# A change to a kernel

A Trainium2 kernel in raw Bass. Each change is traced through the code before it is run; then its result is given, and at the end why.

## The inputs

From the reference program:

~~~python
kernel_name = 'mk_macaron_d1_jaxref_r2_a7ff87'
~~~

The reference program's inputs, by name, type and shape:

~~~text
L0_attn_x: float32 [1, 4096, 1024]
L0_attn_W_in: float32 [2048, 1024]
L0_attn_conv_w: float32 [1024, 4]
L0_attn_conv_b: float32 [1024]
L0_attn_W_xproj: float32 [96, 1024]
L0_attn_W_dt: float32 [1024, 64]
L0_attn_b_dt: float32 [1024]
L0_attn_A_log: float32 [1024, 16]
L0_attn_Dskip: float32 [1024]
L0_attn_W_out: float32 [1024, 1024]
L0_ffn_weight: float32 [1024, 1024]
L0_ffn_bias: float32 [1024]
~~~

## The kernel

This version passes the check below. Parts that the changes do not touch are left out, as marked.

~~~python
from contextlib import ExitStack
import concourse.bass as bass
from concourse import mybir
ALU = mybir.AluOpType
ACT = mybir.ActivationFunctionType
AX_X = mybir.AxisListType.X
F32 = mybir.dt.float32
F16 = mybir.dt.float16
I32 = mybir.dt.int32
RADD = bass.bass_isa.ReduceOp.add
RABSMAX = bass.bass_isa.ReduceOp.absmax
P = 128
L, D = 4096, 1024
NS = 16
R = 64
G = D // P
HALF = 512
T1 = 512
C1 = L // T1
TT1 = T1 // P
T2 = 256
C2 = L // T2
TT2 = T2 // P
XS = 512.0
WS = 8192.0
YS = 16.0
EXPONENT = 0x7F800000
TINY = 1e-30
EPS = 1e-5
EPS_FFN = 1e-10
ROUND = 1.5 * 2.0 ** 23
def wait(eng, sem, count):
    if isinstance(count, int) and count <= 0:
        return
    eng.wait_ge(sem, count)
def wait_alone(eng, sem, count):
    if not isinstance(count, int):
        eng.wait_ge(sem, 1)
    wait(eng, sem, count)
# ... lines 40 to 50 left out
def row_scale(pool, nc, vn, minus_half, sn, ready, chain, done, used, k):
    wait(pool, ready, k + 1)
    wait(pool, used, k)
    nc.gpsimd.tensor_tensor(sn[:, 0:1], vn[:, 0:1], minus_half, ALU.pow).then_inc(chain, 1)
    wait(pool, chain, k + 1)
    nc.gpsimd.tensor_tensor(sn[:, 1:2], vn[:, 1:2], sn[:, 0:1], ALU.mult).then_inc(done, 1)
def first_pass(nc, sem, ins, tern, wu_all, consts, ident, split_dram, dram):
    with ExitStack() as ctx:
        def sb(name, shape, dt=F32):
            return ctx.enter_context(nc.sbuf_tensor(name, shape, dt))
# ... lines 61 to 69 left out
        x1 = [sb(f"x1_{i}", [P, D]) for i in range(2)]
# ... lines 71 to 101 left out
        def bank(name, shape=(P, HALF)):
            return ctx.enter_context(nc.psum_tensor(name, list(shape), F32))
# ... lines 104 to 140 left out
        NU = len(units) // 2
        def last(k):
            return isinstance(k, int) and k + 1 >= L // P
        def s_units(j, phase, kinds="xycd"):
            before = sum(per_phase[j][:phase]) + sum(sum(n) for n in per_phase[:j])
            return [(v, *units[v]) for v in range(before, before + per_phase[j][phase]) if units[v][0] in kinds]
        def s_units_before(j, phase):
            if phase:
                return s_units(j, phase - 1, "d")
            return s_units(j - 1, 3, "d") if j else []
        def unit_at(d, kind, g):
            v = units.index((kind, g))
            return v % 2, d * NU + v // 2 + 1
        def turned(k, f_on):
            if isinstance(k, int):
                return 0 < k <= L // P
            return f_on
        def had_u(i, j):
            before = i if j else i - 1
            return not isinstance(i, int) or 0 <= before < C1
        ITEMS, PER_STEP = 24, 3
        def w_items(i, j):
            if not isinstance(i, int) or i > 0:
                return []
            first = ((i + 1) * TT1 + j) * PER_STEP
            return [(t, t // 8, t % 4, t % 8 >= 4) for t in range(first, first + PER_STEP)]
        def drive(eng, step, prologue=None):
            if prologue:
                prologue()
            for j in range(TT1):
                step(-1, 1, j, True, False, False)
            for j in range(TT1):
                step(0, 0, j, True, True, False)
            for i in range(1, C1 - 1):
                for j in range(TT1):
                    step(i, i % 2, j, True, True, True)
            for j in range(TT1):
                step(C1 - 1, (C1 - 1) % 2, j, False, True, True)
            for j in range(TT1):
                step(C1, C1 % 2, j, False, False, True)
        with nc.Block() as block:
            @block.sync
            def _(sp):
# ... lines 184 to 189 left out
                def load_x(k, b, row):
                    wait_alone(sp, xn_done[0], k - 1)
                    wait_alone(sp, xb_done, k - 1)
                    sp.dma_start(xin[b][:], ins["x"][bass.ds(row, P), :]).then_inc(x_loaded[b], 16)
                sources = [ins["W_in"].rearrange("(k p) m -> p k m", p=P)[:, :, 0:D],
                           ins["W_in"].rearrange("(k p) m -> p k m", p=P)[:, :, D:2 * D],
                           ins["W_out"].rearrange("(k p) m -> p k m", p=P)]
                def load_w(t):
                    if t < ITEMS:
                        wait(sp, w_item_done, t - 2)
                        sp.dma_start(w_stage[t % 3].rearrange("p (k m) -> p k m", k=2),
                                     sources[t // 8][:, 2 * (t % 4):2 * (t % 4) + 2, :]).then_inc(w_loaded[t % 3], 16)
                def store_w(t, m, q):
                    wait(sp, w_item_done, t + 1)
                    sp.dma_start(split_dram[m - 1].rearrange("p (a k m) -> p a k m", a=2, k=G)[:, :, 2 * q:2 * q + 2, :],
                                 w_parts[t % 2]).then_inc(parts_stored[t % 2], 16)
# ... lines 206 to 238 left out
                def step(i, par, j, f_on, u_on, s_on):
# ... lines 240 to 253 left out
                    if k == 2:
                        sp.wait_ge(const_done, 1)
                        sp.dma_start(dram["hb"], half_bias[:]).then_inc(hb_stored, 16)
                    if f_on:
                        wait_alone(sp, x1_done, k * 2 + 2)
                        sp.dma_start(dram["x1"][bass.ds(k * P, P), :], x1[j % 2][:]).then_inc(x1_stored[j % 2], 16)
                        if not last(k + 1):
                            load_x(k + 2, j % 2, k * P + 2 * P)
# ... lines 262 to 275 left out
            def _(pool):
                def prologue():
                    nc.gpsimd.memset(minus_half, -0.5).then_inc(ident_step, 1)
                    nc.gpsimd.memset(ident[:], 0.0).then_inc(ident_step, 1)
                    pool.wait_ge(ident_step, 2)
                    nc.gpsimd.affine_select(out=ident[:], in_=ident[:], compare_op=ALU.not_equal, fill=1.0, base=0,
                                            pattern=[[-1, P]], channel_multiplier=1).then_inc(ident_step, 1)
                    row_scale(pool, nc, vn[0], minus_half, sn[0], stats_ready[0], pow_done[0], scale_ready[0],
                              xn_done[0], 0)
                    over_partitions(3, RADD)
                def over_partitions(m, op):
                    pool.wait_ge(part_done, (m + 1) % 4 + 1)
                    nc.gpsimd.partition_all_reduce(whole[:, m, 1:2], whole[:, m, 0:1], P, op).then_inc(whole_done, 1)
                def s_work(d, dpar, j, phase):
                    for v, kind, g in s_units_before(j, phase):
                        q = d * G + g
                        wait(pool, dt_done, q + 1)
                        wait(pool, dt_stored[g % 2], (d * (G // 2) + g // 2) * 32)
                        nc.gpsimd.tensor_tensor(dtu[g % 2], dt[g % 2][:], u[dpar][:, g, :], ALU.mult).then_inc(dtu_done, 1)
                def step(i, par, j, f_on, u_on, s_on):
                    k = (i + 1) * TT1 + j
                    if f_on:
                        wait(pool, x_loaded[j % 2], ((i + 1) * 2 + j // 2 + 1) * 16)
                        wait(pool, x1_stored[j % 2], ((i + 1) * 2 + j // 2) * 16)
                        wait(pool, xn_done[1], k - 1)
                        if isinstance(k, int) and k == 0:
                            pool.wait_ge(const_done, 1)
                        nc.gpsimd.tensor_tensor(x1[j % 2][:], xin[j % 2][:], half_bias[:], ALU.add).then_inc(xb_done, 1)
                        if not last(k):
                            row_scale(pool, nc, vn[0], minus_half, sn[0], stats_ready[0], pow_done[0],
                                      scale_ready[0], xn_done[0], k + 1)
                    if f_on:
                        row_scale(pool, nc, vn[1], minus_half, sn[1], stats_ready[1], pow_done[1],
                                  scale_ready[1], xn_done[1], k)
                    for t, m, q, split in w_items(i, j):
                        if t % 8 == 3:
                            over_partitions(m, RABSMAX)
                    if s_on:
                        for phase in range(4):
                            s_work(i - 1, 1 - par, j, phase)
                drive(pool, step, prologue)
            @block.scalar
            def _(act):
                def normalise(n, src, k):
                    wait(act, scale_ready[n], k + 1)
                    wait(act, tr_full[n][1], k)
                    nc.scalar.activation(xn[n][:], src, ACT.Identity, bias=sn[n][:, 1:2],
                                         scale=sn[n][:, 0:1]).then_inc(xn_done[n], 1)
                def high(n, k, dst, b):
                    wait(act, tr_full[n][b], k + 1)
                    nc.scalar.activation(dst, p_tr[b][:].rearrange("p (g t) -> p g t", g=4), ACT.Copy).then_inc(hi_done[n][b], 1)
                def u_work(i, g):
                    q = i * G + g
                    wait(act, u_full, q + 1)
                    wait(act, conv_done, q - 1)
                    nc.scalar.activation(up[g % 2][:, 3:3 + T1], p_u[g % 2][:], ACT.Copy,
                                         scale=consts["u_scale"]).then_inc(up_done, 1)
                def silu(i, par, g):
                    q = i * G + g
                    wait(act, conv_done, q + 1)
                    if g == 0:
                        wait(act, dtu_done, (i - 1) * G)
                        b, m = unit_at(i - 2, "y", G - 1)
                        wait(act, s_full[b], m)
                    nc.scalar.activation(u[par][:, g, :], acc[g % 2][:], ACT.Silu).then_inc(silu_done, 1)
                def s_work(d, j, phase):
                    for v, kind, g in s_units(j, phase, "xd"):
# ... lines 343 to 348 left out
                        if kind == "d":
# ... lines 350 to 359 left out
                            wait(act, s_free[v % 2], d * NU + v // 2 + 1)
                            nc.scalar.activation(ex[g % 2], ex[g % 2], ACT.Exp, scale=-1.0).then_inc(exp_done, 1)
                            wait(act, exp_done, q + 1)
                            nc.scalar.activation(lg[g % 2], ex[g % 2], ACT.Ln, bias=1.0).then_inc(ln_done, 1)
# ... lines 364 to 374 left out
                def w_high(i, j, which):
                    for t, m, q, split in w_items(i, j)[which]:
                        if split:
                            act.wait_ge(factor_done, m + 1)
                            act.wait_ge(w_loaded[t % 3], (t // 3 + 1) * 16)
                            if m:
                                wait(act, parts_stored[t % 2], 16 * (((m - 1) * 4 + q) // 2))
                            hi = w_parts[t % 2][:, 0] if m else wu[0][:, 2 * q:2 * q + 2, :]
                            nc.scalar.activation(hi, w_stage[t % 3].rearrange("p (k m) -> p k m", k=2), ACT.Copy,
                                                 scale=tmp[:, m, 2:3]).then_inc(w_hi_done, 1)
# ... lines 385 to 421 left out
            def _(dve):
                def low(n, k, src_hi, dst, b):
                    wait(dve, hi_done[n][b], k + 1)
                    nc.vector.tensor_tensor(dst, p_tr[b][:].rearrange("p (g t) -> p g t", g=4), src_hi,
                                            ALU.subtract).then_inc(tr_split[n][b], 1)
# ... lines 427 to 443 left out
                def s_work(d, dpar, j, phase):
                    for v, kind, g in s_units(j, phase, "cy") + s_units_before(j, phase):
# ... lines 446 to 461 left out
                        if kind == "d":
# ... lines 463 to 472 left out
                            wait(dve, dt_stored[g % 2], (d * (G // 2) + g // 2) * 32)
                            nc.vector.tensor_tensor(dt[g % 2][:], res[:], rel[g % 2], ALU.add).then_inc(dt_done, 1)
                steps = [0]
                def link(ins_):
                    steps[0] += 1
                    ins_.then_inc(w_small, 1)
                    dve.wait_ge(w_small, steps[0])
                def over_quarters(m, n, op):
                    link(nc.vector.tensor_reduce(whole[:, m, 0:1], part[:, m, 0:n], AX_X, op))
                    nc.vector.memset(small[:, 42:43], 0.0).then_inc(part_done, 1)
# ... lines 483 to 496 left out
                    nc.vector.tensor_scalar(consts["ffn_scale"], tmp[:, 3, 0:1], 0.5 / XS, None, ALU.mult)
# ... lines 498 to 641 left out
                def prologue():
                    pe.wait_ge(ident_step, 3)
                    turn(0, 0)
# ... lines 645 to 669 left out
def second_pass(nc, sem, ins, tern, consts, ident, split_dram, dram, out):
    with ExitStack() as ctx:
        def sb(name, shape, dt=F32):
            return ctx.enter_context(nc.sbuf_tensor(name, shape, dt))
        wz = sb("wz", [P, 2, G, D], F16)
        wo = sb("wo", [P, 2, G, D], F16)
        neg_a = sb("neg_a", [P, G, NS])
        carry = sb("carry", [P, NS, G])
        edge_dt = sb("edge_dt", [P, 1, G])
        factor = [sb(f"carry_factor{i}", [P, NS, G]) for i in range(2)]
        dt = sb("dt_", [P, G, T2])
        dtu = [sb(f"dtu_{k}", [P, G // 2, T2]) for k in range(3)]
        ct = [sb(f"ct_{i}", [P, TT2, NS]) for i in range(2)]
        NB = 2
        bb = [sb(f"bb{i}", [P, NB, T2]) for i in range(2)]
        dbu = [sb(f"dbu{i}", [P, G, T2]) for i in range(2)]
        h = [sb(f"h{i}", [P, G, T2]) for i in range(2)]
        y = [[sb(f"y{i}{t}", [P, D]) for t in range(TT2)] for i in range(2)]
        xz = sb("xz_2", [P, 2, G, T2], F16)
        x1 = [sb(f"x1_2{t}", [P, D]) for t in range(TT2)]
        q = [sb(f"q{i}", [P, HALF]) for i in range(2 * TT2)]
        tokt = sb("tokt", [P, 2, G, P], F16)
        minus_ident = sb("minus_ident", [P, P], F16)
        xn = sb("xn_2", [P, D])
        o = [sb(f"o{i}", [P, HALF]) for i in range(2)]
        y2 = sb("y2", [P, D])
        part = [sb(f"y_part{i}", [P, D]) for i in range(3)]
        small = sb("small2", [P, 48])
        stats, mv, vn, sn = small[:, 0:12], small[:, 12:14], small[:, 14:16], small[:, 16:18]
        gs = [small[:, 20 + 8 * t:28 + 8 * t] for t in range(TT2)]
        def banks(name, n, shape=(P, HALF)):
            return [ctx.enter_context(nc.psum_tensor(f"{name}{i}", list(shape), F32)) for i in range(n)]
        p_da = banks("p_da", 2)
        p_ht = banks("p_ht", TT2, (P, D))
        p_g = banks("p_g", 2)
        const_loaded, a_done = (sem(n) for n in ("const_loaded2", "a_done"))
        w_loaded = [sem("wz_loaded"), sem("wo_loaded")]
        carry_set, da_zeroed, product_done = sem("carry_set"), sem("da_zeroed"), sem("product_done")
        edge_loaded, edge_arg, edge_done = sem("edge_loaded"), sem("edge_arg"), sem("edge_done")
        dt_loaded = [sem(f"dt2_pair_loaded{p}") for p in range(G // 2)]
        dtu_loaded = [sem(f"dtu2_half_loaded{k}") for k in range(3)]
        ct_loaded = [sem(f"ct2_loaded{i}") for i in range(2)]
        y_summed, y2_summed = [sem(f"y{i}_part_summed") for i in range(2)], sem("y2_part_summed")
        y_loaded = [sem(f"y2_loaded{i}") for i in range(2)]
        b_loaded = [sem(f"b2_loaded{i}") for i in range(2)]
        xz_loaded = sem("xz2_loaded")
        x1_loaded = [sem(f"x1_2_loaded{t}") for t in range(TT2)]
        da_done, dbu_done, scan_done, carry_done = (sem(n) for n in ("da_done", "dbu_done", "scan_done", "carry_done"))
        ht_full = [sem(f"ht_full{t}") for t in range(TT2)]
        y_added = [sem(f"y_added{t}") for t in range(TT2)]
        g_full = [sem(f"g_full{i}") for i in range(2)]
        g_free = [sem(f"g_free{i}") for i in range(2)]
        th_done, gate_done = sem("th_done"), sem("gate_done")
        tok_chain, tok_scale, y_scaled, hi_done = (sem(n) for n in ("tok_chain", "tok_scale", "y_scaled", "hi2_done"))
        abs_summed = sem("y_abs_summed")
        minus_set, hi_taken = sem("minus_ident_set"), sem("hi2_taken")
        ln_chain, stats_ready, pow_done, scale_ready, xn_done = (
            sem(n) for n in ("ln2_chain", "stats2_ready", "pow2_done", "scale2_ready", "xn2_done"))
        xb_done = [sem(f"x1_bias_added{t}") for t in range(TT2)]
        o_stored = [sem(f"o_stored{i}") for i in range(2)]
        FFN = {0: [("n", 1, 0), ("n", 1, 1)], 1: [("f", 1, 0)], 2: [("f", 1, 1)]}
        OUT = {4: [("t", 0, 0), ("t", 0, 1)], 5: [("o", 0, 0)], 6: [("o", 0, 1)], 7: [("t", 1, 0), ("t", 1, 1)],
               8: [("o", 1, 0)], 9: [("o", 1, 1)], 10: [("n", 0, 0), ("n", 0, 1)], 13: [("f", 0, 0)],
               14: [("f", 0, 1)]}
        ZED = {3: [("z", 0, 0)], 11: [("z", 1, 0)], 12: [("z", 1, 1)], 15: [("z", 0, 1)]}
        Z_NTH = {(0, 0): 0, (1, 0): 1, (1, 1): 2, (0, 1): 3}
        HALVES = {("t", 0): 0, ("t", 1): 2, ("n", 0): 4, ("n", 1): 6}
        def halves_before(i, n):
            return [(j, kind, t) for on, j, kind, t in
                    ((flags(i)[1] and n == 5, i, "t", 0), (flags(i)[1] and n == 8, i, "t", 1),
                     (flags(i)[1] and n == 11, i, "n", 0), (flags(i)[0] and n == 1, i - 1, "n", 1)) if on]
        PARTED = tuple(range(1, NS))
        Y2_FIRST, MERGE = 2, NS
        Y_SUM, Y2_SUM = (1, 3, 5, 7, 9, 11, 13, MERGE, 15), (4, 6, 8, 10, 12, 14)
        SUMMED = tuple(n for n in PARTED if n != Y2_FIRST)
        def summed(c, n):
            if n in Y_SUM:
                return y_summed[c % 2], (c // 2 * len(Y_SUM) + Y_SUM.index(n) + 1) * 16
            return y2_summed, (c * len(Y2_SUM) + Y2_SUM.index(n) + 1) * 16
        def part_of(c, n):
            return c * len(SUMMED) + SUMMED.index(n)
        def flags(i):
            if isinstance(i, int):
                return 2 <= i, 1 <= i <= C2, i < C2
            return True, True, True
        def sequence(i):
            return [(n, *unit) for n in range(NS) for on, table in zip(flags(i), (FFN, OUT, ZED)) if on
                    for unit in table.get(n, [])]
        def base(i):
            if isinstance(i, int) and i < 2:
                return i * 2
            if isinstance(i, int) and i == C2 + 1:
                return base(C2) + 8
            return (i - 2) * 10 + 10
        def place(i, kind, t, x):
            j = i + 1 if (kind, t) == ("n", 1) else i
            at = [u[1:] for u in sequence(j)].index((kind, t, x))
            return at % 2, base(j) + at // 2
        def more(i):
            return not (isinstance(i, int) and i >= C2 - 1)
        def edge(i):
            return not (isinstance(i, int) and i + 2 >= C2)
        def drive(eng, body, prologue):
            prologue()
            for i in range(C2 + 2):
                body(i, i % 2)
        with nc.Block() as block:
            @block.sync
            def _(sp):
                def load_scan(c, par):
                    for t in range(TT2):
                        wait(sp, y_added[t], (c - 1) * NS)
                    with nc.allow_non_contiguous_dma(reason="64 bytes a token"):
                        sp.dma_start(ct[par][:], dram["ct"][bass.ds(c * T2, T2), :].rearrange("(t p) n -> p t n", p=P)
                                     ).then_inc(ct_loaded[par], 16)
                def load_dtu(c, f):
                    k = 2 * c + f
                    if k >= 3:
                        wait(sp, product_done, ((k - 3) // 2 * NS + NS - 1) * 2 + (k - 3) % 2 + 1)
                    sp.dma_start(dtu[k % 3][:], dram["dtu"][bass.ds(c, 1), :, 4 * f:4 * f + 4].rearrange(
                        "c p g t -> p (c g) t")).then_inc(dtu_loaded[k % 3], 16)
                def load_dt(c, p):
                    if not (isinstance(c, int) and c == 0):
                        wait_alone(sp, da_done, (c - 1) * (NS * 4) + (NS - 1) * 4 + p + 1)
                    sp.dma_start(dt[:, 2 * p:2 * p + 2, :], dram["dt"][bass.ds(c, 1), :, 2 * p:2 * p + 2].rearrange(
                        "c p g t -> p (c g) t")).then_inc(dt_loaded[p], 16)
                def load_y(c, par):
                    if not (isinstance(c, int) and c < 2):
                        b, m = place(c - 1, "t", 1, 1)
                        wait_alone(sp, g_full[b], m + 1)
                    for t in range(TT2):
                        sp.dma_start(y[par][t][:], dram["y0"][bass.ds(c * T2 + t * P, P), :]).then_inc(y_loaded[par], 16)
                def load_b(c, n):
                    wait_alone(sp, dbu_done, c * NS + n - NB)
                    s = n // NB % 2
                    sp.dma_start(bb[s][:].rearrange("p n t -> p (n t)"),
                                 dram["b"].rearrange("c n t -> c (n t)")[bass.ds(c, 1), n * T2:(n + NB) * T2]
                                 .to_broadcast([P, NB * T2])).then_inc(b_loaded[s], 16)
                def load_xz(c):
                    if not (isinstance(c, int) and c == 0):
                        b, m = place(c - 1, "z", 0, 1)
                        wait_alone(sp, g_full[b], m + 1)
                    for a in range(2):
                        sp.dma_start(xz[:, a].rearrange("p k t -> p (k t)"),
                                     dram["xz"][bass.ds(c, 1), a].rearrange("c p n -> p (c n)")).then_inc(xz_loaded, 16)
                def load_x1(c, t):
                    if c:
                        for x in range(2):
                            b, m = place(c + t, "f", t, x)
                            wait(sp, g_free[b], m + 1)
                    sp.dma_start(x1[t][:], dram["x1"][bass.ds(c * T2 + t * P, P), :]).then_inc(x1_loaded[t], 16)
                def load_edge(c):
                    wait_alone(sp, edge_arg, c - 1)
                    if not (isinstance(c, int) and c < 2):
                        sp.wait_ge(edge_arg, 1)
                    with nc.allow_non_contiguous_dma(reason="a column"):
                        sp.dma_start(edge_dt[:, 0, :], dram["dt"][bass.ds(c, 1)].rearrange(
                            "c p g t -> p (c g) t")[:, :, 0]).then_inc(edge_loaded, 16)
                def load_w(k):
                    sp.dma_start((wz, wo)[k][:].rearrange("p a k m -> p (a k m)"), split_dram[k]).then_inc(w_loaded[k], 16)
# ... lines 830 to 835 left out
                        load_dtu(0, f)
                    load_scan(0, 0)
                    load_b(0, 0)
                    load_edge(1)
                    load_y(0, 0)
                    load_xz(0)
                def store(c, t, x):
                    b, m = place(c + 1 + t, "f", t, x)
                    wait(sp, g_free[b], m + 1)
                    sp.dma_start(out[bass.ds(c * T2 + t * P, P), x * HALF:(x + 1) * HALF], o[x][:]).then_inc(o_stored[x], 16)
                def body(i, par):
                    e_on, c_on, z_on = flags(i)
                    for n in range(NS):
                        if z_on and n % NB == 0:
                            if n + NB < NS:
                                load_b(i, n + NB)
                            elif more(i):
                                load_b(i + 1, 0)
                        if isinstance(i, int) and i == 0 and n in (0, 5):
                            load_w(n // 5)
                        if z_on and more(i) and n == 2:
                            load_scan(i + 1, 1 - par)
                        if z_on and edge(i) and n == 6:
                            load_edge(i + 2)
                        if e_on and n in (1, 3, 4):
                            store(i - 2, *{1: (0, 1), 3: (1, 0), 4: (1, 1)}[n])
                        if c_on and n in (1, 7):
                            load_x1(i - 1, n // 7)
                        if z_on and more(i) and n == 12:
                            load_dtu(i + 1, 0)
                        if z_on and more(i) and n == 15:
                            load_dtu(i + 1, 1)
                            for p in range(G // 2):
                                load_dt(i + 1, p)
                        if c_on and n == 15:
                            store(i - 1, 0, 0)
                        if z_on and more(i) and n == 9:
                            load_y(i + 1, 1 - par)
                        if z_on and i and n == 1:
                            load_xz(i)
                drive(sp, body, prologue)
                for x in range(2):
                    sp.wait_ge(o_stored[x], 16 * C2 * TT2)
            @block.gpsimd
            def _(pool):
                def edge_argument(c, par):
                    wait(pool, edge_loaded, c * 16)
                    nc.gpsimd.tensor_tensor(factor[par][:], edge_dt[:].to_broadcast([P, NS, G]),
                                            neg_a[:].rearrange("p g n -> p n g"), ALU.mult).then_inc(edge_arg, 1)
                def prologue():
                    nc.gpsimd.memset(carry[:], 0.0).then_inc(carry_set, 1)
                    pool.wait_ge(a_done, 2)
                    pool.wait_ge(carry_set, 1)
                    edge_argument(1, 1)
# ... lines 890 to 904 left out
                def keep(c, cpar, n):
                    wait(pool, scan_done, c * (NS * 4) + n * 4 + 4)
                    if n == 0 and not (isinstance(c, int) and c == C2 - 1):
                        wait(pool, edge_done, c + 1)
                    nc.gpsimd.tensor_tensor(carry[:, n, :], h[n % 2][:, :, T2 - 1], factor[1 - cpar][:, n, :],
                                            ALU.mult).then_inc(carry_done, 1)
                def add_part(c, cpar, n):
                    into, sums, done = (y[cpar][1], Y_SUM, y_summed[cpar]) if n in Y_SUM else (y2, Y2_SUM, y2_summed)
                    wait(pool, y_added[1], c * NS + n + 1)
                    if sums.index(n):
                        wait(pool, *summed(c, sums[sums.index(n) - 1]))
                    pool.dma_start(into[:], part[part_of(c, n) % 3][:], accum_op=ALU.add).then_inc(done, 16)
                def merge(c, cpar):
                    wait(pool, *summed(c, Y2_SUM[-1]))
                    wait(pool, *summed(c, Y_SUM[Y_SUM.index(MERGE) - 1]))
                    pool.dma_start(y[cpar][1][:], y2[:], accum_op=ALU.add).then_inc(y_summed[cpar], 16)
                def gate(c, cpar, t):
                    wait(pool, y_added[t], c * NS + NS)
                    if t:
                        wait(pool, *summed(c, Y_SUM[-1]))
                    for x in range(2):
                        b, m = place(c, "z", t, x)
                        wait(pool, g_free[b], m + 1)
                        half = y[cpar][t][:, x * HALF:(x + 1) * HALF]
                        nc.gpsimd.tensor_tensor(half, q[2 * t + x][:], half, ALU.mult).then_inc(gate_done, 1)
                def add_bias(c, t):
                    wait(pool, xn_done, c * TT2 + t + 1)
                    pool.dma_start(x1[t][:], dram["hb"], accum_op=ALU.add).then_inc(xb_done[t], 16)
                def body(i, par):
                    e_on, c_on, z_on = flags(i)
                    for n in range(NS):
                        if z_on:
                            if n >= 2:
                                keep(i, par, n - 2)
                            elif c_on:
                                keep(i - 1, 1 - par, NS - 2 + n)
                            times_b(i, par, n)
                            if edge(i) and n == 8:
                                edge_argument(i + 2, par)
                            if n - 3 in SUMMED:
                                add_part(i, par, n - 3)
                        if e_on and n == 0:
                            add_bias(i - 2, 1)
                        if c_on:
                            if n in (0, 1, 3):
                                add_part(i - 1, 1 - par, {0: 13, 1: 14, 3: 15}[n])
                            if n in (2, 5):
                                gate(i - 1, 1 - par, n // 5)
                            if n == 2:
                                merge(i - 1, 1 - par)
                            if n in (10, 13):
                                row_scale(pool, nc, vn, consts["minus_half"], sn, stats_ready, pow_done, scale_ready,
                                          xn_done, (i - 1) * TT2 + n // 13)
                            if n == 12:
                                add_bias(i - 1, 0)
                drive(pool, body, prologue)
            @block.scalar
            def _(act):
                def prologue():
                    act.wait_ge(const_loaded, 16)
                    nc.scalar.activation(neg_a[:], neg_a[:], ACT.Exp).then_inc(a_done, 1)
                    act.wait_ge(a_done, 1)
                    nc.scalar.mul(neg_a[:], neg_a[:], -1.0).then_inc(a_done, 1)
                    act.wait_ge(a_done, 2)
                    act.wait_ge(da_zeroed, 4)
                    edge_decays(0, 1, 1)
                def edge_decays(m, par, count):
                    wait(act, edge_arg, m + count)
                    nc.scalar.activation(factor[par][:], factor[par][:], ACT.Exp).then_inc(edge_done, 1)
                def decays(i, par, n, pairs):
                    for p in pairs:
                        if n == 0:
                            wait(act, dt_loaded[p], i * 16 + 16)
                        wait(act, scan_done, i * (NS * 4) + n * 4 + p - 1)
                        for k in range(2):
                            g = 2 * p + k
                            ins_ = nc.scalar.activation(p_da[p % 2][:, k * T2 + 1:(k + 1) * T2], dt[:, g, 1:], ACT.Exp,
                                                        scale=neg_a[:, g, n:n + 1])
                        ins_.then_inc(da_done, 1)
                def part_state(i, par, n):
                    if n == PARTED[0]:
                        wait(act, ct_loaded[par], (i - par) * 8 + 16)
                    if n == Y2_FIRST:
                        into = y2
                        if i:
                            wait(act, *summed(i - 1, MERGE))
                    else:
                        k = part_of(i, n)
                        into = part[k % 3]
                        if k >= 3:
                            wait(act, *summed((k - 3) // len(SUMMED), SUMMED[(k - 3) % len(SUMMED)]))
                    wait(act, ht_full[1], i * NS + n + 1)
                    nc.scalar.activation(into[:], p_ht[1][:], ACT.Copy, scale=ct[par][:, 1, n:n + 1]
                                         ).then_inc(y_added[1], 1)
                def tanh(i, t, x):
                    b, m = place(i, "z", t, x)
                    wait(act, g_full[b], m + 1)
                    wait(act, gate_done, (i - 1) * 4 + 2 * t + 2)
                    nc.scalar.activation(q[2 * t + x][:], p_g[b][:], ACT.Tanh, scale=consts["half_z"]).then_inc(th_done, 1)
                def high(i, kind, t):
                    for x in range(2):
                        b, m = place(i, kind, t, x)
                        wait(act, g_full[b], m + 1)
                        nc.scalar.activation(tokt[:, 0, 4 * x:4 * x + 4, :], p_g[b][:].rearrange("p (g t) -> p g t", g=4),
                                             ACT.Copy).then_inc(hi_done, 1)
                def low(i, kind, t):
                    for x in range(2):
                        b, m = place(i, kind, t, x)
                        wait(act, hi_taken, (i - 1) * 8 + HALVES[kind, t] + x + 1)
                        nc.scalar.activation(tokt[:, 1, 4 * x:4 * x + 4, :], p_g[b][:].rearrange("p (g t) -> p g t", g=4),
                                             ACT.Copy).then_inc(g_free[b], 1)
                def mean_abs(i, c, cpar, t):
                    wait(act, gate_done, c * 4 + 2 * t + 2)
                    wait(act, abs_summed, c * TT2 + t)
                    if t == 0 and not (isinstance(i, int) and i == 1):
                        wait(act, xn_done, c * TT2)
                        b, m = place(i - 1, "n", 1, 1)
                        wait(act, g_full[b], m + 1)
                    nc.scalar.activation(xn[:], y[cpar][t][:], ACT.Abs, scale=1.0 / D,
                                         accum_out=gs[t][:, 0:1]).then_inc(abs_summed, 1)
                def scale_y(c, cpar, t):
                    wait(act, tok_scale, c * TT2 + t + 1)
                    nc.scalar.activation(y[cpar][t][:], y[cpar][t][:], ACT.Copy, scale=gs[t][:, 3:4]).then_inc(y_scaled, 1)
                def normalise(i, c, t):
                    wait(act, scale_ready, c * TT2 + t + 1)
                    wait(act, abs_summed, c * TT2 + TT2)
                    if not (isinstance(i, int) and i == 1 and t == 0):
                        b, m = place(i if t else i - 1, "n", 1 - t, 1)
                        wait(act, g_full[b], m + 1)
                    nc.scalar.activation(xn[:], x1[t][:], ACT.Identity, bias=sn[:, 1:2], scale=sn[:, 0:1]).then_inc(xn_done, 1)
                def body(i, par):
                    e_on, c_on, z_on = flags(i)
                    c = i - 1
                    for n in range(NS):
                        if z_on:
                            decays(i, par, n, (0, 1))
                        for unit in halves_before(i, n):
                            low(*unit)
                        if c_on and n == 10:
                            normalise(i, c, 0)
                        if c_on and n == 0:
                            tanh(c, 0, 1)
                        if z_on and n in (4, 12, 13):
                            tanh(i, n // 12, n - 12 if n >= 12 else 0)
                        if z_on:
                            decays(i, par, n, (2, 3))
                            if n - 1 in PARTED:
                                part_state(i, par, n - 1)
                            if edge(i) and n == 10:
                                edge_decays(i, par, 2)
                        if c_on and n == 0:
                            part_state(i - 1, 1 - par, NS - 1)
                        if e_on and n == 0:
                            high(i - 1, "n", 1)
                        if c_on:
                            if n in (2, 5):
                                mean_abs(i, c, 1 - par, n // 5)
                            if n in (3, 6):
                                scale_y(c, 1 - par, n // 6)
                            if n in (4, 7):
                                high(i, "t", n // 7)
                            if n == 10:
                                high(i, "n", 0)
                            if n == 14:
                                normalise(i, c, 1)
                drive(act, body, prologue)
            @block.vector
            def _(dve):
                def prologue():
                    for b in range(2):
                        for k in range(2):
                            nc.vector.memset(p_da[b][:, k * T2:k * T2 + 1], 0.0).then_inc(da_zeroed, 1)
                    dve.wait_ge(da_zeroed, 4)
                    nc.vector.tensor_scalar(minus_ident[:], ident[:], -1.0, None, ALU.mult).then_inc(minus_set, 1)
                def scans(i, n, half):
                    if half == 0:
                        wait(dve, dbu_done, i * NS + n + 1)
                        wait(dve, carry_done, i * NS + n - 1)
                    for p in range(2 * half, 2 * half + 2):
                        wait(dve, da_done, i * (NS * 4) + n * 4 + p + 1)
                        nc.vector.tensor_tensor_scan(h[n % 2][:, 2 * p:2 * p + 2, :].rearrange("p g t -> p (g t)"), p_da[p % 2][:],
                                                     dbu[n % 2][:, 2 * p:2 * p + 2, :].rearrange("p g t -> p (g t)"),
                                                     0.0, ALU.mult, ALU.add).then_inc(scan_done, 1)
# ... lines 1088 to 1098 left out
                def add_state_before(i, par, n, t):
                    if n and flags(i)[2]:
                        add_state(i, par, n - 1, t)
                    if n == 0 and flags(i)[1]:
                        add_state(i - 1, 1 - par, NS - 1, t)
                def silu_part(i, t, x):
                    b, m = place(i, "z", t, x)
                    wait(dve, th_done, i * 4 + Z_NTH[t, x] + 1)
                    nc.vector.scalar_tensor_tensor(out=q[2 * t + x][:], in0=q[2 * t + x][:], scalar=1.0, in1=p_g[b][:],
                                                   op0=ALU.add, op1=ALU.mult).then_inc(g_free[b], 1)
                def add_product(i, t, x):
                    b, m = place(i, "o", t, x)
                    wait(dve, g_full[b], m + 1)
                    if x == 0:
                        wait(dve, x1_loaded[t], (i - 1) * 16 + 16)
                        wait(dve, tok_scale, (i - 1) * TT2 + t + 1)
                    half = x1[t][:, x * HALF:(x + 1) * HALF]
                    nc.vector.scalar_tensor_tensor(out=half, in0=p_g[b][:], scalar=gs[t][:, 4:5], in1=half,
                                                   op0=ALU.mult, op1=ALU.add).then_inc(g_free[b], 1)
                def finish(i, c, t, x):
                    b, m = place(i, "f", t, x)
                    wait(dve, g_full[b], m + 1)
                    wait(dve, o_stored[x], (c * TT2 + t) * 16)
                    if x == 0:
                        wait(dve, xb_done[t], (c + 1) * 16)
                    nc.vector.scalar_tensor_tensor(out=o[x][:], in0=p_g[b][:], scalar=consts["ffn_scale"],
                                                   in1=x1[t][:, x * HALF:(x + 1) * HALF],
                                                   op0=ALU.mult, op1=ALU.add).then_inc(g_free[b], 1)
                def token_scale(c, cpar, t):
                    k = (c * TT2 + t) * 3
                    wait(dve, abs_summed, c * TT2 + t + 1)
                    nc.vector.tensor_scalar(gs[t][:, 0:1], gs[t][:, 0:1], TINY, None, ALU.max).then_inc(tok_chain, 1)
                    wait(dve, tok_chain, k + 1)
                    nc.vector.tensor_scalar(gs[t][:, 1:2].bitcast(I32), gs[t][:, 0:1].bitcast(I32), EXPONENT, None,
                                            ALU.bitwise_and).then_inc(tok_chain, 1)
                    wait(dve, tok_chain, k + 2)
                    nc.vector.reciprocal(gs[t][:, 2:3], gs[t][:, 1:2]).then_inc(tok_chain, 1)
                    nc.vector.tensor_scalar(gs[t][:, 4:5], gs[t][:, 1:2], consts["out_scale"], 1.0 / YS, ALU.mult, ALU.mult)
                    wait(dve, tok_chain, k + 3)
                    nc.vector.tensor_scalar(gs[t][:, 3:4], gs[t][:, 2:3], YS, None, ALU.mult).then_inc(tok_scale, 1)
                def body(i, par):
                    e_on, c_on, z_on = flags(i)
                    for n in range(NS):
                        if z_on:
                            scans(i, n, 0)
                        if c_on and n == 0:
                            silu_part(i - 1, 0, 1)
                        if z_on and n in (4, 12, 13):
                            silu_part(i, n // 12, n - 12 if n >= 12 else 0)
                        if c_on and n in (3, 6):
                            token_scale(i - 1, 1 - par, n // 6)
                        add_state_before(i, par, n, 0)
                        if c_on and n in (7, 10):
                            add_product(i, n // 10, 1)
                        if z_on:
                            scans(i, n, 1)
                        add_state_before(i, par, n, 1)
                        if c_on and n in (6, 9):
                            add_product(i, n // 9, 0)
                        if e_on and n in (2, 3):
                            finish(i, i - 2, 1, n - 2)
                        if c_on and n in (14, 15):
                            finish(i, i - 1, 0, n - 14)
                        if c_on:
                            if n in (8, 11):
                                t = n // 11
                                for x in range(2):
                                    b, m = place(i, "o", t, x)
                                    wait(dve, g_free[b], m + 1)
                                row_stats(dve, nc, x1[t], stats, mv, vn, small[:, 40:41], ln_chain, stats_ready,
                                          scale_ready, (i - 1) * TT2 + t)
                drive(dve, body, prologue)
            @block.tensor
            def _(pe):
                def turn_state(c, n):
                    wait(pe, scan_done, c * (NS * 4) + n * 4 + 4)
                    for t in range(TT2):
                        wait(pe, y_added[t], c * NS + n)
                        for g in range(G):
                            mm = nc.tensor.transpose(p_ht[t][:, g * P:(g + 1) * P], h[n % 2][:, g, t * P:(t + 1) * P], ident[:])
                        mm.then_inc(ht_full[t], 1)
                def unit(i, par, kind, t, x):
                    b, m = place(i - 1 if (kind, t) == ("n", 1) else i, kind, t, x)
                    wait(pe, g_free[b], m)
                    cols = slice(x * HALF, (x + 1) * HALF)
                    n = 0
                    if kind in "tn":
                        if kind == "t":
                            src = y[1 - par][t]
                            wait(pe, y_scaled, (i - 1) * TT2 + t + 1)
                        else:
                            src = xn
                            wait(pe, xn_done, (i - 1 - t) * TT2 + t + 1)
                        for k in range(4):
                            g = 4 * x + k
# ... lines 1194 to 1223 left out
                def take_high(i, kind, t):
                    if isinstance(i, int) and i == 1:
                        pe.wait_ge(minus_set, 1)
                    for x in range(2):
                        b, m = place(i, kind, t, x)
                        wait(pe, hi_done, (i - 1) * 8 + HALVES[kind, t] + x + 1)
                        nc.tensor.matmul(p_g[b][:], minus_ident[:], tokt[:, 0, 4 * x:4 * x + 4, :],
                                         start=False, stop=True, skip_group_check=True).then_inc(hi_taken, 1)
                def wait_evac(i, kind, t, a):
                    b, m = place(i, kind, t, a)
                    wait(pe, g_free[b], m + 1)
                def body(i, par):
                    e_on, c_on, z_on = flags(i)
                    seq = sequence(i)
                    for n in range(NS):
                        for half in halves_before(i, n):
                            take_high(*half)
                        if n and z_on:
                            turn_state(i, n - 1)
                        if n == 0 and c_on:
                            turn_state(i - 1, NS - 1)
                        for slot, kind, t, x in seq:
                            if slot == n:
                                unit(i, par, kind, t, x)
                drive(pe, body, lambda: None)
def macaron_block(nc, ins, out):
    dram = {
        "x1": nc.dram_tensor("x1_scratch", [L, D], F32, kind="Internal").ap(),
        "xz": nc.dram_tensor("xz_scratch", [C2, 2, P, G * T2], F16, kind="Internal").ap(),
        "y0": nc.dram_tensor("y0_scratch", [L, D], F32, kind="Internal").ap(),
        "dt": nc.dram_tensor("dt_scratch", [C2, P, G, T2], F32, kind="Internal").ap(),
        "dtu": nc.dram_tensor("dtu_scratch", [C2, P, G, T2], F32, kind="Internal").ap(),
        "b": nc.dram_tensor("b_scratch", [C2, NS, T2], F32, kind="Internal").ap(),
        "hb": nc.dram_tensor("half_bias_scratch", [P, D], F32, kind="Internal").ap(),
        "ct": nc.dram_tensor("ct_scratch", [L, NS], F32, kind="Internal").ap(),
    }
    split = [nc.dram_tensor(f"{n}_split", [P, 2 * G * D], F16, kind="Internal").ap() for n in ("wz", "wo")]
    with ExitStack() as ctx:
        def sem(name):
            return ctx.enter_context(nc.semaphore(name))
        tern = ctx.enter_context(nc.sbuf_tensor("tern", [P, G, D], F16))
        ident = ctx.enter_context(nc.sbuf_tensor("ident", [P, P], F32))
        c = ctx.enter_context(nc.sbuf_tensor("consts", [P, 8], F32))
        consts = {n: c[:, k:k + 1] for k, n in enumerate(("ffn_scale", "u_scale", "half_z", "out_scale", "minus_half"))}
        with nc.sbuf_tensor("wu", [P, 2, G, D], F16) as wu_t:
            first_pass(nc, sem, ins, tern, wu_t[:], consts, ident, split, dram)
        second_pass(nc, sem, ins, tern, consts, ident, split, dram, out)
def kernel(L0_attn_x, L0_attn_W_in, L0_attn_conv_w, L0_attn_conv_b, L0_attn_W_xproj, L0_attn_W_dt, L0_attn_b_dt,
# ... lines 1272 to 1281 left out
    ins = {n: nc.dram_tensor("in_" + n, list(a.shape), mybir.dt.from_np(a.dtype), kind="ExternalInput").ap()
           for n, a in arrays.items()}
    out = nc.dram_tensor("out", [L, D], F32, kind="ExternalOutput").ap()
# ... lines 1285 to 1288 left out
~~~

## The check

Each version is built for the chip and then run in the instruction-level simulator with its race detector on. The run must end, and the outputs must be finite and agree with the reference within bounds. A version can fail by a data race, a semaphore race, a deadlock, NaN or inf, wrong values, a read of memory that it has not written, or a refusal by the build. The simulator fills memory that was never written with NaN and refuses most reads of bytes that still belong to an earlier tile. The race detector takes semaphore waits and drains, with what follows from them, as order. Queue order serves between TensorE's matmuls and transposes, except in the row-tile case below; on another engine it does not order a compute instruction's write after an earlier compute instruction's read, whatever the distance. It also counts as data races, when nothing orders them, two engines on one PSUM bank and 32-partition quadrant, reads included; two matmuls from different row tiles of one tiling mode into one bank and quadrant; and two Pool instructions in which different Q7 cores both read or both write the same 16 partitions, the cores being counted from each operand's start partition. A wait on an engine's compute instruction covers its earlier compute instructions. Most reads of SBUF or PSUM bytes last written under another tensor's name are refused, padding included.

## Change 1, to the kernel above

~~~diff
--- before.py
+++ after.py
@@ -677,7 +677,8 @@
         carry = sb("carry", [P, NS, G])
         edge_dt = sb("edge_dt", [P, 1, G])
         factor = [sb(f"carry_factor{i}", [P, NS, G]) for i in range(2)]
-        dt = sb("dt_", [P, G, T2])
+        NR = 6
+        dt = [sb(f"dt_{k}", [P, 2, T2]) for k in range(NR)]
         dtu = [sb(f"dtu_{k}", [P, G // 2, T2]) for k in range(3)]
         ct = [sb(f"ct_{i}", [P, TT2, NS]) for i in range(2)]
         NB = 2
@@ -691,7 +692,6 @@
         tokt = sb("tokt", [P, 2, G, P], F16)
         minus_ident = sb("minus_ident", [P, P], F16)
         xn = sb("xn_2", [P, D])
-        o = [sb(f"o{i}", [P, HALF]) for i in range(2)]
         y2 = sb("y2", [P, D])
         part = [sb(f"y_part{i}", [P, D]) for i in range(3)]
         small = sb("small2", [P, 48])
@@ -706,7 +706,7 @@
         w_loaded = [sem("wz_loaded"), sem("wo_loaded")]
         carry_set, da_zeroed, product_done = sem("carry_set"), sem("da_zeroed"), sem("product_done")
         edge_loaded, edge_arg, edge_done = sem("edge_loaded"), sem("edge_arg"), sem("edge_done")
-        dt_loaded = [sem(f"dt2_pair_loaded{p}") for p in range(G // 2)]
+        dt_loaded = [sem(f"dt2_pair_loaded{k}") for k in range(NR)]
         dtu_loaded = [sem(f"dtu2_half_loaded{k}") for k in range(3)]
         ct_loaded = [sem(f"ct2_loaded{i}") for i in range(2)]
         y_summed, y2_summed = [sem(f"y{i}_part_summed") for i in range(2)], sem("y2_part_summed")
@@ -726,7 +726,7 @@
         ln_chain, stats_ready, pow_done, scale_ready, xn_done = (
             sem(n) for n in ("ln2_chain", "stats2_ready", "pow2_done", "scale2_ready", "xn2_done"))
         xb_done = [sem(f"x1_bias_added{t}") for t in range(TT2)]
-        o_stored = [sem(f"o_stored{i}") for i in range(2)]
+        o_stored = [[sem(f"o_stored{t}{x}") for x in range(2)] for t in range(TT2)]
         FFN = {0: [("n", 1, 0), ("n", 1, 1)], 1: [("f", 1, 0)], 2: [("f", 1, 1)]}
         OUT = {4: [("t", 0, 0), ("t", 0, 1)], 5: [("o", 0, 0)], 6: [("o", 0, 1)], 7: [("t", 1, 0), ("t", 1, 1)],
                8: [("o", 1, 0)], 9: [("o", 1, 1)], 10: [("n", 0, 0), ("n", 0, 1)], 13: [("f", 0, 0)],
@@ -789,10 +789,11 @@
                     sp.dma_start(dtu[k % 3][:], dram["dtu"][bass.ds(c, 1), :, 4 * f:4 * f + 4].rearrange(
                         "c p g t -> p (c g) t")).then_inc(dtu_loaded[k % 3], 16)
                 def load_dt(c, p):
-                    if not (isinstance(c, int) and c == 0):
-                        wait_alone(sp, da_done, (c - 1) * (NS * 4) + (NS - 1) * 4 + p + 1)
-                    sp.dma_start(dt[:, 2 * p:2 * p + 2, :], dram["dt"][bass.ds(c, 1), :, 2 * p:2 * p + 2].rearrange(
-                        "c p g t -> p (c g) t")).then_inc(dt_loaded[p], 16)
+                    k = 4 * c + p
+                    if k >= NR:
+                        wait(sp, da_done, ((k - NR) // 4 * NS + NS - 1) * 4 + (k - NR) % 4 + 1)
+                    sp.dma_start(dt[k % NR][:], dram["dt"][bass.ds(c, 1), :, 2 * p:2 * p + 2].rearrange(
+                        "c p g t -> p (c g) t")).then_inc(dt_loaded[k % NR], 16)
                 def load_y(c, par):
                     if not (isinstance(c, int) and c < 2):
                         b, m = place(c - 1, "t", 1, 1)
@@ -815,8 +816,7 @@
                 def load_x1(c, t):
                     if c:
                         for x in range(2):
-                            b, m = place(c + t, "f", t, x)
-                            wait(sp, g_free[b], m + 1)
+                            wait(sp, o_stored[t][x], c * 16)
                     sp.dma_start(x1[t][:], dram["x1"][bass.ds(c * T2 + t * P, P), :]).then_inc(x1_loaded[t], 16)
                 def load_edge(c):
                     wait_alone(sp, edge_arg, c - 1)
@@ -842,7 +842,8 @@
                 def store(c, t, x):
                     b, m = place(c + 1 + t, "f", t, x)
                     wait(sp, g_free[b], m + 1)
-                    sp.dma_start(out[bass.ds(c * T2 + t * P, P), x * HALF:(x + 1) * HALF], o[x][:]).then_inc(o_stored[x], 16)
+                    sp.dma_start(out[bass.ds(c * T2 + t * P, P), x * HALF:(x + 1) * HALF],
+                                 x1[t][:, x * HALF:(x + 1) * HALF]).then_inc(o_stored[t][x], 16)
                 def body(i, par):
                     e_on, c_on, z_on = flags(i)
                     for n in range(NS):
@@ -859,13 +860,15 @@
                             load_edge(i + 2)
                         if e_on and n in (1, 3, 4):
                             store(i - 2, *{1: (0, 1), 3: (1, 0), 4: (1, 1)}[n])
-                        if c_on and n in (1, 7):
+                        if c_on and n in (3, 7):
                             load_x1(i - 1, n // 7)
-                        if z_on and more(i) and n == 12:
+                        if z_on and more(i) and n == 11:
                             load_dtu(i + 1, 0)
+                            for p in range(NR - 4):
+                                load_dt(i + 1, p)
                         if z_on and more(i) and n == 15:
                             load_dtu(i + 1, 1)
-                            for p in range(G // 2):
+                            for p in range(NR - 4, 4):
                                 load_dt(i + 1, p)
                         if c_on and n == 15:
                             store(i - 1, 0, 0)
@@ -874,8 +877,9 @@
                         if z_on and i and n == 1:
                             load_xz(i)
                 drive(sp, body, prologue)
-                for x in range(2):
-                    sp.wait_ge(o_stored[x], 16 * C2 * TT2)
+                for t in range(TT2):
+                    for x in range(2):
+                        sp.wait_ge(o_stored[t][x], 16 * C2)
             @block.gpsimd
             def _(pool):
                 def edge_argument(c, par):
@@ -973,12 +977,13 @@
                     nc.scalar.activation(factor[par][:], factor[par][:], ACT.Exp).then_inc(edge_done, 1)
                 def decays(i, par, n, pairs):
                     for p in pairs:
+                        m = 4 * i + p
                         if n == 0:
-                            wait(act, dt_loaded[p], i * 16 + 16)
+                            wait(act, dt_loaded[m % NR], (m // NR + 1) * 16)
                         wait(act, scan_done, i * (NS * 4) + n * 4 + p - 1)
                         for k in range(2):
                             g = 2 * p + k
-                            ins_ = nc.scalar.activation(p_da[p % 2][:, k * T2 + 1:(k + 1) * T2], dt[:, g, 1:], ACT.Exp,
+                            ins_ = nc.scalar.activation(p_da[p % 2][:, k * T2 + 1:(k + 1) * T2], dt[m % NR][:, k, 1:], ACT.Exp,
                                                         scale=neg_a[:, g, n:n + 1])
                         ins_.then_inc(da_done, 1)
                 def part_state(i, par, n):
@@ -1118,11 +1123,10 @@
                 def finish(i, c, t, x):
                     b, m = place(i, "f", t, x)
                     wait(dve, g_full[b], m + 1)
-                    wait(dve, o_stored[x], (c * TT2 + t) * 16)
                     if x == 0:
                         wait(dve, xb_done[t], (c + 1) * 16)
-                    nc.vector.scalar_tensor_tensor(out=o[x][:], in0=p_g[b][:], scalar=consts["ffn_scale"],
-                                                   in1=x1[t][:, x * HALF:(x + 1) * HALF],
+                    half = x1[t][:, x * HALF:(x + 1) * HALF]
+                    nc.vector.scalar_tensor_tensor(out=half, in0=p_g[b][:], scalar=consts["ffn_scale"], in1=half,
                                                    op0=ALU.mult, op1=ALU.add).then_inc(g_free[b], 1)
                 def token_scale(c, cpar, t):
                     k = (c * TT2 + t) * 3
~~~

### Trace

**Step 1. Hunks, in order.**
- SBUF: `dt_` [P,8,256] becomes six tensors `dt_0..dt_5` of [P,2,256]. `o0`, `o1` are dropped.
- Semaphores: `dt_loaded` goes from 4 to 6, `o_stored` from 2 to a 2x2 table by `[t][x]`.
- `load_dt`: slot `k % 6` with `k = 4c + p`, and a wait only for `k >= 6`.
- `load_x1`: waits on `o_stored[t][x]` instead of `g_free`.
- `store`: source is a half of `x1[t]`.
- SP body: `load_x1(.,0)` moves from n=1 to n=3. `load_dtu(i+1,0)` moves from 12 to 11, with `load_dt` p=0,1 beside it. p=2,3 stay at 15.
- Final SP waits: four, of 16*C2.
- `decays`: reads `dt[m % NR][:, k, 1:]` with the new load count.
- `finish`: output in place over `x1[t]`, and the `o_stored` wait is gone.

**Step 2. Space and semaphores.** The dt storage grows from 8*256*4 = 8192 B to 6*2*256*4 = 12288 B per partition. The two `o` tensors freed 2*2048 = 4096 B. Net growth is 0. The second pass now creates 63 semaphores, four more than before. The first pass's list is left out, so the total cannot be formed from print; four is a small addition.

**Step 3. Does a dt slot get overwritten while ScalarE still reads it?** `da_done` is incremented once per (i,n,p), so pair (i,15,p) gives i*64+60+p+1. The wait is `((k - NR) // 4 * NS + NS - 1) * 4 + (k - NR) % 4 + 1`.
- k=4,5 (c=1): slots 4,5, first use, no wait.
- k=6 (c=1,p=2): slot 0, earlier user 0 = (0,0), waits 61. The count after (0,15,0) is 61.
- k=8 (c=2,p=0): slot 2, earlier user (0,p=2), waits 63.
- k=34 (c=8,p=2): slot 4, earlier user 28 = (7,0), waits 7*64+61 = 509.
- k=63 (c=15,p=3): slot 3, earlier user 57 = (14,1), waits 14*64+62 = 958.

Each count is the last read of the earlier user, and the increment is on the second of the two activations, which covers the first. The overwrite is ordered.

**Step 4. Do the readers wait for the right load?** `wait(act, dt_loaded[m % NR], (m // NR + 1) * 16)`: m=6 waits 32 on semaphore 0, the second load into slot 0; m=63 waits 176 on semaphore 3, the eleventh (3,9,...,63). Two DMAs in flight on one semaphore would let the count fill early, as the Trainium skill's DMA page warns. The second load into a slot is issued only after `da_done` of its old reader, which itself followed the wait on the first load. At most one is in flight per semaphore. The waits stand at n == 0 only, but ScalarE passes them in program order, so n=1..15 are covered.

**Step 5. Chunk 0 and shapes.** The prologue's `load_dt(0, p)` calls lie in left-out lines; with c=0 the function now takes k=p<6 and no wait. The DRAM side is "p (c g) t" with c=1, g=2, giving [P,2,256], equal to `dt[k][:]`. The activation reads [P,255] into 255 PSUM columns as before. Other uses of `dt` or `o` in `times_b` or `add_state` cannot be seen, nor can a first-pass tensor name that might equal `dt_0`; neither is guessed at.

**Step 6. Can the earlier loads at n=11 block SP?** `load_dtu(i+1,0)` has k=2i+2. For i=0 it is 2, so no wait; for i=1, k-3=1 asks for chunk 0's second half at n=15, already due by body 1. `load_dt(i+1,0..1)` asks for chunk i-1's pairs 2,3 at n=15. Nothing from chunk i is required, so SP moves on. At n=15, p=2,3 ask for chunk i's pairs 0,1, which ScalarE does not make dependent on later SP work.

**Step 7. In-place `finish`: is every earlier access to `x1[t]` ordered before the write?** Queue order on VectorE does not place the write after `row_stats`'s earlier read. The chain is `row_stats` -> `stats_ready` -> `row_scale` -> `scale_ready` -> `normalise` (which reads `x1[t]`) -> `xn_done` -> `add_bias` -> `wait(dve, xb_done[t], (c + 1) * 16)`. The first link's increment is in left-out `row_stats`, but `row_scale` needs the statistics. The accumulate DMA also ends before `xb_done`. For x=1 there is no wait of its own, but the x=0 call precedes it on VectorE and has waited. The `add_product` writes come before `row_stats` by its `g_free` waits. Input and output are identical element by element, in SBUF, with one PSUM input, which is legal.

**Step 8. Does `store` read finished bytes, undisturbed?** It waits on `place(c + 1 + t, "f", t, x)`, exactly the unit that `finish` frees. `finish(...,1)` writes columns 512..1023 while the x=0 store reads 0..511: disjoint.

**Step 9. Does `load_x1` overwrite too early, or wait for a store not yet issued?** Body 2: c=1, `load_x1(1,0)` at n=3 needs `o_stored[0][0]`, `[0][1]` >= 16. `store(0,0,0)` was issued in body 1 at n=15, `store(0,0,1)` in body 2 at n=1. `load_x1(1,1)` at n=7 needs stores from n=3 and n=4 of body 2. Body 16: c=15 needs 240, which is stores 0..14, the last in body 15 n=15 and body 16 n=1,3,4. Each source precedes its wait on SP, so the wait cannot be circular by itself. Since each load awaits the previous stores, one store is in flight per semaphore.

**Step 10. Does the delay from n=1 to n=3 close a cycle?** At n=3 SP first waits for `store(i-2,1,0)`, freed by VectorE's `finish` at n=2. That needs the body i n=0,1 units on chunk i-2 and `xb_done[1]`, none of which use the new `x1[0]`. `load_scan` at n=2 needs `y_added` i*16, made in body i n=0. The first consumer of the new `x1[0]` is `add_product(i,0,0)` at n=6, after everything SP waits on for n=3. For t=1 the consumer is at n=9, after the n=7 load. Body 1 has c=0 and no store wait.

**Step 11. Tail.** Body 16 issues `store(15,0,0)`, body 17 the other three for chunk 15. Each semaphore receives 16 stores, 256 = 16*C2, equal to the final wait.

**Step 12. Weighing.** The riskiest new access is the `load_x1` write over bytes that a store still reads; `wait(sp, o_stored[t][x], c * 16)` closes it. The dt ring is closed by the `da_done` counts of step 3. What remains is the unseen lines and names. The forecast is that the version passes.

Verdict before the run: it passes the check (chance of passing: 90 in 100).

### Result

The version passed the check. It also gave the right result on a Trainium2 chip.

## Why change 1 passed

A near version failed with a semaphore race:

~~~text
SemaphoreRace: SP (I-10690) waits for semaphore $233 o_stored0 >= 464, which can be met by SP (I-10684) (incremented it to 464) and also by SP (I-10688) (incremented it to 480): on hardware the wait may pass after either.
~~~

From that version to this one:

~~~diff
--- before.py
+++ after.py
@@ -727,5 +727,5 @@
             sem(n) for n in ("ln2_chain", "stats2_ready", "pow2_done", "scale2_ready", "xn2_done"))
         xb_done = [sem(f"x1_bias_added{t}") for t in range(TT2)]
-        o_stored = [sem(f"o_stored{i}") for i in range(2)]
+        o_stored = [[sem(f"o_stored{t}{x}") for x in range(2)] for t in range(TT2)]
         FFN = {0: [("n", 1, 0), ("n", 1, 1)], 1: [("f", 1, 0)], 2: [("f", 1, 1)]}
         OUT = {4: [("t", 0, 0), ("t", 0, 1)], 5: [("o", 0, 0)], 6: [("o", 0, 1)], 7: [("t", 1, 0), ("t", 1, 1)],
@@ -817,5 +817,5 @@
                     if c:
                         for x in range(2):
-                            wait(sp, o_stored[x], ((c - 1) * TT2 + t + 1) * 16)
+                            wait(sp, o_stored[t][x], c * 16)
                     sp.dma_start(x1[t][:], dram["x1"][bass.ds(c * T2 + t * P, P), :]).then_inc(x1_loaded[t], 16)
                 def load_edge(c):
@@ -844,5 +844,5 @@
                     wait(sp, g_free[b], m + 1)
                     sp.dma_start(out[bass.ds(c * T2 + t * P, P), x * HALF:(x + 1) * HALF],
-                                 x1[t][:, x * HALF:(x + 1) * HALF]).then_inc(o_stored[x], 16)
+                                 x1[t][:, x * HALF:(x + 1) * HALF]).then_inc(o_stored[t][x], 16)
                 def body(i, par):
                     e_on, c_on, z_on = flags(i)
@@ -878,6 +878,7 @@
                             load_xz(i)
                 drive(sp, body, prologue)
-                for x in range(2):
-                    sp.wait_ge(o_stored[x], 16 * C2 * TT2)
+                for t in range(TT2):
+                    for x in range(2):
+                        sp.wait_ge(o_stored[t][x], 16 * C2)
             @block.gpsimd
             def _(pool):
~~~

The easiest break is `load_x1`, which overwrites `x1[t]` while an output store may still be reading it, since the stores now read `x1` itself. It holds through `wait(sp, o_stored[t][x], c * 16)`, with one semaphore for each tile and half. The next store on a given `[t][x]` follows that load, so only one increment of 16 is ever pending.

The near version counted both tiles on `o_stored[x]` and waited for `((c - 1) * TT2 + t + 1) * 16`. The message's 464 is 29*16, so c=15, t=0: `load_x1(15, 0)` in body 16 at n=3. The 29th increment is likely `store(14,0,0)` and the 30th, to 480, `store(14,1,0)`. That second store is issued at n=3 just ahead of the load, so both could be in flight and either could satisfy the wait.

The deciding rule, that a wait must not be met by an increment that it did not count and that is ordered neither after the wait nor after the counted increments, lies behind the message. The DMA page of the Trainium skill gives the mechanism: two DMAs in flight on one semaphore can fill a count before the first has landed. The near version on a chip: not run.

The trace in hindsight. The forecast was right. Step 9 decided it: with `o_stored[t][x]`, "one store is in flight per semaphore", and the awaited stores (16 for c=1, 240 for c=15) are issued on SP before the waits. Step 4 applied the same test to `dt_loaded`. Recounted: 63 semaphores; `da_done` waits 61, 63, 509 and 958; `dt_loaded` counts 32 and 176; a final 256. Steps 2, 5 and 7 leaned partly on left-out lines: the first-pass semaphores, the prologue's `load_dt` calls and possible other uses or names, and `row_stats`. The result settles those doubts, with no build refusal, stale read or race, and the chip run agrees.

To carry over. When output stores start reading a buffer that a later load refills, check that each store's increment which the refill's wait does not count is ordered after that wait or after the increments it counts; a semaphore counted across tiles can break this.
